# A change to a kernel

A Trainium2 kernel in raw Bass. Each change is traced through the code before it is run; then its result is given, and at the end why.

## The inputs

From the reference program:

~~~python
kernel_name = 'mk_gnn_resnorm_d4_gnn_r8_589de8'
~~~

The reference program's inputs, by name, type and shape:

~~~text
x: float32 [6250, 128]
src: int32 [206250]
dst: int32 [206250]
edge_weight: float32 [206250]
edge_weight1: float32 [206250, 1]
L0_gnn_query_kernel: float32 [128, 128]
L0_gnn_query_bias: float32 [128]
L0_gnn_key_kernel: float32 [128, 128]
L0_gnn_key_bias: float32 [128]
L0_gnn_kernel: float32 [128, 128]
L0_gnn_bias: float32 [128]
L1_gnn_theta_w: float32 [128, 128]
L1_gnn_phi_w: float32 [128, 128]
L1_gnn_fc1_w: float32 [128, 128]
L1_gnn_bn0_g: float32 [128]
L1_gnn_bn0_b: float32 [128]
L1_gnn_bn1_g: float32 [128]
L1_gnn_bn1_b: float32 [128]
L2_gnn_W: float32 [128, 128]
L2_gnn_b: float32 [128]
L2_gnn_gamma: float32 [128]
L2_gnn_beta: float32 [128]
L3_gnn_W1: float32 [128, 128]
L3_gnn_b1: float32 [128]
L3_gnn_W2: float32 [128, 128]
L3_gnn_b2: float32 [128]
~~~

## The kernel

This version passes the check below. Parts that the changes do not touch are left out, as marked.

~~~python
from contextlib import ExitStack
import concourse.bass as bass
from concourse import mybir
F32 = mybir.dt.float32
BF16 = mybir.dt.bfloat16
I32 = mybir.dt.int32
U32 = mybir.dt.uint32
U8 = mybir.dt.uint8
ALU = mybir.AluOpType
ACT = mybir.ActivationFunctionType
AX = mybir.AxisListType.X
P = 128
# ... lines 13 to 15 left out
G = 4
GE = G * P
# ... lines 18 to 24 left out
        self.NB = -(-nodes // P)
        self.NB1 = (self.NB + 2) // 2 * 2
# ... lines 27 to 31 left out
        self.T = -(-s.E // P)
# ... lines 33 to 42 left out
        self.eng, self.sem, self.n = eng, sem, 0
# ... lines 44 to 47 left out
    def go(self, ins):
        self.n += 1
        ins.then_inc(self.sem, 1)
# ... lines 51 to 64 left out
    def sb(name, cols, dt=F32, parts=P):
        return ctx.enter_context(nc.sbuf_tensor(name, [parts, cols], dt))
    def ps(name, cols, dt=F32):
        return ctx.enter_context(nc.psum_tensor(name, [P, cols], dt))
    def sem(name, own=False):
        if own:
            return k["sems"].ctx.enter_context(nc.semaphore(name))
        taken.append(k["sems"].take(name))
        return taken[-1]
# ... lines 74 to 77 left out
        sb, ps, sem = scope(nc, ctx, k)
# ... lines 79 to 98 left out
                c.go(nc.vector.tensor_copy(k["iota_2"][:, :], f2[:, :]))
# ... lines 100 to 108 left out
                c.go(nc.vector.tensor_scalar(k["before"][:, 3 * P:], ff[:, :], col, None, ALU.is_lt))
                c.step(nc.vector.tensor_scalar(k["after"][:, :], ff[:, :], col, None, ALU.is_gt))
# ... lines 111 to 122 left out
def phase_sort_input(nc, s, z, k, a, key_in, other_in, weight_in, tag):
    with ExitStack() as ctx:
        sb, ps, sem = scope(nc, ctx, k)
# ... lines 126 to 139 left out
        cleared, loaded, stored = sem("cleared"), sem("loaded"), sem("stored")
# ... lines 141 to 158 left out
        with nc.Block() as block:
            @block.sync
            def _(sp):
                sp.wait_ge(cleared, 2 if wf is None else 3)
# ... lines 163 to 181 left out
            def _(pool):
                if not z.LT:
                    return
                nc.gpsimd.iota(li[:, :].rearrange("q (c l) -> q c l", l=P), pattern=[[P * P, z.C], [1, P]],
                               base=-z.T * P, channel_multiplier=P).then_inc(loop_iota, 1)
            @block.vector
            def _(dve):
                c = Chain(dve, step)
                nc.vector.memset(ki[:, :], s.PAD).then_inc(cleared, 1)
                nc.vector.memset(oi[:, :], 0).then_inc(cleared, 1)
                if wf is not None:
                    nc.vector.memset(wf[:, :], 0.0).then_inc(cleared, 1)
# ... lines 194 to 234 left out
                if not z.LT:
                    dve.wait_ge(nxt_in, 16)
                    c.step(nc.vector.tensor_tensor(nxt[:, :], nxt[:, :], kf[:, :], ALU.is_lt))
                    nc.vector.tensor_reduce(bad[:, :], nxt[:, :], AX, ALU.add).then_inc(bad_made, 1)
# ... lines 239 to 264 left out
class Histogram:
    def __init__(self, nc, s, k, a, sb, ps, sem, tag):
# ... lines 267 to 270 left out
        self.made = [sem(f"onehot_made{u}") for u in range(2)]
# ... lines 272 to 276 left out
    def vector_half(self, dve, i, u):
# ... lines 278 to 280 left out
        one_hot(self.nc, self.k, self.hi1[u], self.s.NB1, self.a["hi"], t0).then_inc(self.made[u], 1)
# ... lines 282 to 288 left out
    def tensor_half(self, pe, i, u):
        pe.wait_ge(self.made[u], i)
# ... lines 291 to 296 left out
def phase_block_counts(nc, s, z, k, a, tag):
    NB1, W = s.NB1, 16 * s.NB1
    with ExitStack() as ctx:
        sb, ps, sem = scope(nc, ctx, k)
        R = range(2)
# ... lines 302 to 304 left out
        made, used = [sem(f"bc_made{u}") for u in R], [sem(f"bc_used{u}") for u in R]
# ... lines 306 to 308 left out
        def hot(u, t0):
            return nc.vector.tensor_tensor(hi1[u][:, :].rearrange("p (m v t) -> p m v t", m=2, t=8), iota,
                                           a["hi"][:, bass.ds(t0, 16)].rearrange("p (m t) -> p m t", t=8).unsqueeze(2)
                                           .broadcast_to([P, 2, NB1, 8]), ALU.is_equal).then_inc(made[u], 1)
# ... lines 313 to 316 left out
        with nc.Block() as block:
            @block.vector
            def _(dve):
# ... lines 320 to 332 left out
                nc.vector.tensor_reduce(a["in_block"][:, :], tot[:, :].rearrange("p (b t) -> p b t", t=8), AX, ALU.add).then_inc(out, 1)
# ... lines 334 to 336 left out
            def _(pe):
                pe.wait_ge(ready, 2)
                nc.tensor.matmul(tot[:, :], zero_b[:, 0:P], zero_b[:, :], start=True, stop=False)
                with pe.Fori(0, n // 2) as i:
                    for u in R:
                        pe.wait_ge(made[u], i + 1)
                        add(u)
                for u in range(n % 2):
                    pe.wait_ge(made[u], n // 2 + 1)
# ... lines 346 to 372 left out
        sb, ps, sem = scope(nc, ctx, k)
        NB1 = s.NB1
# ... lines 375 to 398 left out
                nc.tensor.matmul(p1[:, NB1:2 * NB1], k["after"][:, :], a["counts"][:, :], start=True, stop=True).then_inc(sums, 1)
# ... lines 400 to 452 left out
                c.step(nc.vector.tensor_copy(L["block"][:, :], pb[0:1, 0:z.NGS]))
def phase_positions(nc, s, z, k, a, tag, counted=None):
    with ExitStack() as ctx:
        sb, ps, sem = scope(nc, ctx, k)
        tally = Histogram(nc, s, k, counted, sb, ps, sem, tag + "c") if counted else None
        NB1 = s.NB1
# ... lines 459 to 464 left out
        sel, base = [sb(f"sel{h}" + tag, 4 * NB1) for h in range(2)], [sb(f"base{h}" + tag, 4) for h in range(2)]
# ... lines 466 to 473 left out
        S = {n: [sem(f"{n}{h}") for h in lots] for n in ("krow_in", "oh_turned", "oh_copied", "looked", "counted", "summed", "pos_ready", "ranked")}
        made = [sem(f"q_made{u}") for u in range(2)]
# ... lines 476 to 482 left out
        with nc.Block() as block:
# ... lines 484 to 491 left out
            def _(dve):
                def build(i, u):
# ... lines 494 to 497 left out
                    one_hot(nc, k, hi1[u], NB1, a["hi"], t0).then_inc(made[u], 1)
# ... lines 499 to 507 left out
                def select(i, h):
                    dve.wait_ge(S["counted"][h], i)
# ... lines 510 to 516 left out
                def total(i, h):
                    v = h % 2
                    dve.wait_ge(S["summed"][h], i * 3 - 2)
                    nc.vector.tensor_reduce(base[v][:, :], sel[v][:, :].rearrange("p (j b) -> p j b", j=4), AX, ALU.add
                                            ).then_inc(S["summed"][h], 1)
# ... lines 522 to 576 left out
            def _(pe):
                with if_needed(pe):
                    if counted:
                        tally.tensor_start()
                    with pe.Fori(1, n + 1) as i:
                        for h in lots:
                            u, v = h // 2, h % 2
                            pe.wait_ge(made[u], i)
# ... lines 585 to 590 left out
                            last.then_inc(S["counted"][h], 1)
# ... lines 592 to 597 left out
                            if counted and v == 1:
                                tally.tensor_half(pe, i, u)
                    if counted:
                        tally.tensor_end()
            @block.scalar
            def _(act):
                with if_needed(act), act.Fori(1, n + 1) as i:
                    for h in lots:
                        act.wait_ge(S["oh_turned"][h], i)
                        nc.scalar.copy(lo1T[h % 2][:, :], tp[h % 2][:, :]).then_inc(S["oh_copied"][h], 1)
def rounds_of(eng, L, z):
    return eng.value_load(L["rounds"][0:1, 0:1], min_val=max(1, z.GMIN // U), max_val=z.NGS // U)
def slow_rounds(eng, L, z):
    return eng.value_load(L["slow"][0:1, 0:1], min_val=1, max_val=z.NGS // U)
# ... lines 612 to 614 left out
def phase_lists(nc, s, z, k, a, L, tag):
    with ExitStack() as ctx:
        sb, ps, sem = scope(nc, ctx, k)
# ... lines 618 to 623 left out
        with nc.Block() as block:
            def load_blocks(eng, first, end, landed):
                def entry(row, b):
                    return eng.value_load(a["block_rows"][0:1, bass.ds(b + row * s.NB1, 1)], min_val=0, max_val=z.rows)
                def load(group, row, n):
                    group = group.with_bounds(min_val=0, max_val=z.NGS - n)
                    row = row.with_bounds(min_val=0, max_val=z.rows)
# ... lines 631 to 658 left out
            def _(dve):
# ... lines 660 to 663 left out
                c.step(nc.vector.tensor_tensor(pgj(L["place"]), r4[:, :, :, 0], base[:, :].unsqueeze(2).broadcast_to([P, z.NGS, G]),
# ... lines 665 to 680 left out
    def sb(name, cols, dt=F32, parts=P):
        return ctx.enter_context(nc.sbuf_tensor(name + tag, [parts, cols], dt))
# ... lines 683 to 691 left out
FIELDS = 5
def pair_hot(nc, out, iota, n, values, pairs):
    return nc.vector.tensor_tensor(out.rearrange("p (q v t) -> p q v t", q=pairs, t=2),
                                   iota[:, 0:2 * n].rearrange("p (v t) -> p v t", t=2).unsqueeze(1).broadcast_to([P, pairs, n, 2]),
                                   values.rearrange("p (q t) -> p q t", t=2).unsqueeze(2).broadcast_to([P, pairs, n, 2]), ALU.is_equal)
def of_pair(out, n, j):
    return out.rearrange("p (q v t) -> p q v t", v=n, t=2)[:, j // 2, :, j % 2]
class Buckets:
# ... lines 700 to 708 left out
        def sb(name, cols, dt=F32, parts=P):
            return ctx.enter_context(nc.sbuf_tensor(name, [parts, cols], dt))
# ... lines 711 to 727 left out
    def windows(self, eng, s):
        return eng.value_load(self.nwin[0:1, 0:1], min_val=s.NB, max_val=self.WM)
    def overs(self, eng, s, b):
        packed = eng.value_load(self.ovpk[0:1, bass.ds(b, 1)], min_val=0, max_val=64 ** self.OV - 1)
        return [((packed >> 6 * j) & 63).with_bounds(min_val=0, max_val=s.NB) for j in range(self.OV)]
    def block(self, eng, s, w):
        return eng.value_load(self.wdb[0:1, bass.ds(w, 1)], min_val=0, max_val=s.NB - 1)
def double_rounds(eng, L, z):
    return ((rounds_of(eng, L, z) + 1) >> 1).with_bounds(min_val=1, max_val=z.NGS // (2 * U))
def phase_bucket_ranks(nc, s, z, k, a, L, B, T):
    C = z.NGS * G
    NB1, FQ, R = s.NB1, FIELDS, 4
    with ExitStack() as ctx:
        sb, ps, sem = scope(nc, ctx, k)
        si, hi_i, lo_i = sb("bk_si", C, I32), sb("bk_hi", C, I32), sb("bk_lo", C, I32)
        sh, pre, eq = sb("bk_sh", C + 32, BF16), sb("bk_pre", C), sb("bk_eq", C)
        rr, rest = sb("bk_rr", C), sb("bk_rest", C)
        same = sb("bk_same", z.NGS)
# ... lines 746 to 759 stand in the diff
        def gq(t, q):
            return t[:, 0:C].rearrange("p (g q t) -> p g q t", q=2, t=2)[:, :, q, :]
        with nc.Block() as block:
            @block.vector
            def _(dve):
                c = Chain(dve, step)
                n = double_rounds(dve, L, z)
                c.step(nc.vector.tensor_copy(si[:, :], L["gather"][:, 0:C]))
                c.go(nc.vector.tensor_single_scalar(hi_i[:, :], si[:, :], 7, ALU.arith_shift_right))
                c.step(nc.vector.tensor_single_scalar(lo_i[:, :], si[:, :], P - 1, ALU.bitwise_and))
                c.go(nc.vector.tensor_copy(sh[:, 0:C], hi_i[:, :]))
                c.go(nc.vector.memset(sh[:, C:], 0.0))
                c.go(nc.vector.memset(same[:, 0:1], 0.0))
# ... lines 773 to 788 stand in the diff
                        else:
                            prev = ro[u][:, NB1:2 * NB1]
                            dve.wait_ge(folded[u], 2 * i + 1)
                        nc.vector.scalar_tensor_tensor(
                            out=ro[u][:, g * 2 * NB1:(g + 1) * 2 * NB1].rearrange("p (c b) -> p c b", c=2),
# ... lines 794 to 811 stand in the diff
                for d in range(1, G):
                    c.step(nc.vector.tensor_tensor(gj(eq)[:, :, d:], gj(sh)[:, :, d:], gj(sh)[:, :, 0:G - d], ALU.is_equal))
                    c.step(nc.vector.tensor_tensor(gj(pre)[:, :, d:], gj(pre)[:, :, d:], gj(eq)[:, :, d:], ALU.add))
                for q in range(2):
                    c.go(nc.vector.tensor_scalar(f5[:, :, q, 0, :], gq(lo_i, q), 1.0, None, ALU.add))
                    c.go(nc.vector.tensor_scalar(f5[:, :, q, 1, :], gq(L["place"], q), 1.0, None, ALU.add))
                    c.step(nc.vector.tensor_copy(f5[:, :, q, 2, :], gq(L["weight"], q)))
                    c.step(nc.vector.tensor_tensor(gq(rest, q), gq(L["weight"], q), f5[:, :, q, 2, :], ALU.subtract))
                    c.step(nc.vector.tensor_copy(f5[:, :, q, 3, :], gq(rest, q)))
# ... lines 821 to 838 stand in the diff
                c.step(nc.vector.tensor_single_scalar(lo_i[:, :], si[:, :], P - 1, ALU.bitwise_and))
                c.go(nc.vector.tensor_copy(T["slot"][:, 0:C], lo_i[:, :]))
                c.go(nc.vector.tensor_copy(rest[:, :], hi_i[:, :]))
                dve.wait_ge(step, c.n)
                c.step(nc.vector.scalar_tensor_tensor(out=T["key"][:, 0:C], in0=rest[:, :], scalar=64.0, in1=sh[:, 0:C],
                                                      op0=ALU.mult, op1=ALU.add))
            @block.tensor
            def _(pe):
                n = double_rounds(pe, L, z)
                with pe.Fori(1, n + 1) as i:
                    for u in range(R):
                        pe.wait_ge(made[u], i)
                        pe.wait_ge(folded[u], 2 * i)
                        for g in range(2):
                            for c, w in enumerate((after_b, ones_b)):
                                for j in range(G):
# ... lines 855 to 883 stand in the diff
    F = 1 + OV
    with ExitStack() as ctx:
        sb, ps, sem = scope(nc, ctx, k)
        ci, ov, inc, m = sb("bt_ci", NB1, I32, NB1), sb("bt_ov", NB1, F32, NB1), sb("bt_inc", NB1, F32, NB1), sb("bt_m", NB1, F32, NB1)
        few, vals, keep, q1 = sb("bt_few", 1, F32, NB1), sb("bt_vals", F, F32, NB1), sb("bt_keep", 1, F32, NB1), sb("bt_q1", 1, F32, NB1)
        blk, dg = sb("bt_blk", OV, F32, NB1), sb("bt_dg", NB1 * (F + OV), F32, NB1)
        rep = ps("bt_rep", NB1 * (F + OV))
        r4 = sb("bt_r4", NB1 * (F + OV))
        xend, xst, xc, adj = sb("bt_xend", NB1), sb("bt_xst", NB1), sb("bt_xc", NB1), sb("bt_adj", NB1)
        idx_i, idx, pk = sb("bt_idx_i", XC, I32), sb("bt_idx", XC), sb("bt_pk", NB1, F32, 1)
        e1, e2 = sb("bt_e1", XC * NB1), sb("bt_e2", XC * NB1)
        got = [sb(f"bt_got{n}", XC) for n in range(5)]
        spans = sb("bt_spans", NB1)
        tab, fl = sb("bt_tab", 96), sb("bt_fl", 2, F32, 1)
        tabT = ps("bt_tabT", P)
        ti, tf = sb("bt_ti", P, I32, 64), sb("bt_tf", P, F32, 32)
        step, idx_made, dg_made, repped, tab_made, turned, rows_made, row_io = (
            sem(x) for x in ("bt_step", "bt_idx", "bt_dg", "bt_rep", "bt_tab", "bt_turned", "bt_rows", "bt_io"))
        kept_in = sem("bt_kept")
        rows = nc.dram_tensor("win_rows", [3, B.XW], F32).ap()
        def by_db(t):
            return t[:, :].unsqueeze(1).broadcast_to([P, XC, NB1])
        def x3(t):
            return t[:, :].rearrange("p (c b) -> p c b", b=NB1)
        with nc.Block() as block:
# ... lines 909 to 913 left out
            def _(dve):
                c = Chain(dve, step)
                cnt = T["count"]
# ... lines 917 to 923 left out
                c.step(nc.vector.tensor_reduce(q1[:, :], ov[:, :], AX, ALU.max))
                c.step(nc.vector.tensor_scalar(keep[:, :], few[:, :], -1.0, 1.0, ALU.mult, ALU.add))
                c.step(nc.vector.tensor_tensor(vals[:, 0:1], q1[:, :], keep[:, :], ALU.mult))
                for q in range(OV):
                    v = vals[:, 1 + q:2 + q]
                    c.step(nc.vector.tensor_scalar(m[:, :], inc[:, :], float(q), None, ALU.is_le))
                    c.step(nc.vector.tensor_reduce(blk[:, q:q + 1], m[:, :], AX, ALU.add))
                    c.step(nc.vector.tensor_tensor(m[:, :], m[:, :], inc[:, :], ALU.mult))
                    c.step(nc.vector.tensor_reduce(q1[:, :], m[:, :], AX, ALU.max))
# ... lines 933 to 937 left out
                ident = k["ident"][0:NB1, 0:NB1].unsqueeze(2)
                d3 = dg[:, :].rearrange("p (b f) -> p b f", f=F + OV)
                c.step(nc.vector.tensor_tensor(d3[:, :, 0:F], ident.broadcast_to([NB1, NB1, F]),
                                               vals[:, :].unsqueeze(1).broadcast_to([NB1, NB1, F]), ALU.mult))
                nc.vector.tensor_tensor(d3[:, :, F:], ident.broadcast_to([NB1, NB1, OV]),
                                        blk[:, :].unsqueeze(1).broadcast_to([NB1, NB1, OV]), ALU.mult).then_inc(dg_made, 1)
# ... lines 944 to 947 left out
                c.go(nc.vector.tensor_copy(T["over"][:, :].rearrange("p (b q) -> p b q", q=OV), v4[:, :, 1:F]))
# ... lines 949 to 976 left out
                by_x = idx[:, :].unsqueeze(2).broadcast_to([P, XC, NB1])
# ... lines 978 to 985 left out
                c.go(nc.vector.tensor_copy(T["wspan"][:, 0:s.NB], spans[0:1, 0:s.NB]))
                for t, v in zip(got, (k["iota_f"], xst, L["gcount"], adj, spans)):
                    c.step(nc.vector.tensor_tensor(x3(e2), x3(e1), v[:, 0:NB1].unsqueeze(1).broadcast_to([P, XC, NB1]), ALU.mult))
                    c.step(nc.vector.tensor_reduce(t[:, :], x3(e2), AX, ALU.add))
# ... lines 990 to 1000 left out
                c.go(nc.vector.memset(T["wcoff"][:, 0:s.NB], 0))
                c.go(nc.vector.memset(B.wdb[:, B.WM:], 0))
                c.step(nc.vector.memset(T["wkey"][:, 0:s.NB], 0.0))
# ... lines 1004 to 1011 left out
            def _(sp):
# ... lines 1013 to 1016 left out
                sp.dma_start(T["wspan"][:, s.NB:], ti[16:16 + XC, :]).then_inc(row_io, 16)
                sp.dma_start(T["wcoff"][:, s.NB:], ti[32:32 + XC, :]).then_inc(row_io, 16)
                sp.dma_start(rows[0:1, :].rearrange("o (c x) -> (o c) x", x=P), tf[0:XC, :]).then_inc(row_io, 16)
                sp.wait_ge(row_io, 64)
                sp.dma_start(T["wkey"][:, s.NB:], rows[0:1, :].broadcast_to([P, B.XW])).then_inc(row_io, 16)
                sp.wait_ge(row_io, 80)
                sp.wait_ge(kept_in, 32)
def phase_bucket_fill(nc, s, z, k, L, B, T):
    NT, OV, FQ = B.AT, B.OV, FIELDS
    with ExitStack() as ctx:
        sb, ps, sem = scope(nc, ctx, k)
# ... lines 1028 to 1037 left out
        def span(eng, w):
            packed = eng.value_load(T["wspan"][0:1, bass.ds(w, 1)], min_val=0, max_val=(1 << 24) - 1)
            b = (packed & 63).with_bounds(min_val=0, max_val=s.NB - 1)
            g0 = ((packed >> 6) & 511).with_bounds(min_val=0, max_val=z.NGS - 1)
            g1 = (packed >> 15).with_bounds(min_val=1, max_val=z.NGS)
            off = eng.value_load(T["wcoff"][0:1, bass.ds(w, 1)], min_val=0, max_val=1 << 20)
            return b, g0, g1, off
        with nc.Block() as block:
            @block.vector
            def _(dve):
# ... lines 1048 to 1052 left out
                with dve.Fori(0, nw) as w:
                    b, g0, g1, off = span(dve, w)
                    nc.vector.tensor_scalar(cur[:, 0:s.NB], cur_iota[:, :], T["wkey"][:, bass.ds(w, 1)], None, ALU.add).then_inc(key_set, 1)
                    nc.vector.scalar_tensor_tensor(out=cur[:, s.NB:], in0=T["wkey"][:, bass.ds(w, 1)].broadcast_to([P, OV]), scalar=4096.0,
                                                   in1=T["over"][:, bass.ds(b * OV, OV)], op0=ALU.mult, op1=ALU.add).then_inc(key_set, 1)
                    dve.wait_ge(key_set, w * 2 + 2)
                    dve.sem_inc(keyed, 1)
                    with dve.Fori(g0, g1) as g:
# ... lines 1061 to 1070 left out
                        nc.vector.tensor_tensor(spread_[:, bass.ds(half * SP_, SP_)].rearrange("p (x v t) -> p x v t", v=NT, t=2),
                                                here.rearrange("p (q y) -> p q y", q=2).unsqueeze(2).broadcast_to([P, 2, FQ, NT * 2]),
                                                T["fields"][:, bass.ds(g * FQ * G, FQ * G)].rearrange("p (x t) -> p x t", t=2)
                                                .unsqueeze(2).broadcast_to([P, 2 * FQ, NT, 2]), ALU.mult).then_inc(spread_made, 1)
# ... lines 1075 to 1093 left out
            def _(act):
                nw = B.windows(act, s)
                act.sem_inc(listed, 1)
                with act.Fori(0, nw) as w:
                    act.wait_ge(win_done, w + 1)
                    act.wait_ge(stored, w * 16 + 16)
                    nc.scalar.copy(lst[:, :], acc[:, :]).then_inc(listed, 1)
# ... lines 1101 to 1139 left out
def phase_spmm(nc, s, k, B, table, width, acc, weighted, tag):
    NQ, AT, OV, FG = B.NQ, B.AT, B.OV, FIELDS * G
    R = Ring(NQ, 4)
    with ExitStack() as ctx:
        sb, ps, sem = scope(nc, ctx, k)
        lst = sb("sp_lst" + tag, 2 * B.cols, BF16)
        oh = [sb(f"sp_oh{r}" + tag, 8 * P, BF16) for r in range(R.size)]
        ohw = [sb(f"sp_ohw{r}" + tag, 3 * G * P, BF16) for r in range(R.size)] if weighted else None
        adj = [sb(f"sp_adj{r}" + tag, G * P, F32 if weighted else BF16) for r in range(R.size)]
        over, total = sb("sp_over" + tag, OV * width, F32 if weighted else BF16), sb("sp_total" + tag, width)
# ... lines 1150 to 1152 left out
        lists_free, lists_go, lists_ready, over_set, gathered, total_free, cleared, added, add_go = (
            sem("sp_" + x) for x in ("lists_free", "lists_go", "lists_ready", "over_set", "gathered", "total_free", "cleared", "added", "add_go"))
# ... lines 1155 to 1157 left out
        with nc.Block() as block:
# ... lines 1159 to 1162 left out
            def _(dve):
                nw = B.windows(dve, s)
                nc.vector.memset(acc[:, :], 0.0).then_inc(cleared, 1)
                dve.sem_inc(lists_free, 2)
                with dve.Fori(0, nw) as w:
                    at = (w & 1) * B.cols
                    dve.wait_ge(lists_ready, w + 1)
                    def pair(q):
                        r = R.slot(q)
                        dve.wait_ge(adj_made[r], R.before(w, q) + 1)
                        pair_one_hot(nc, k, oh[r], lst, at + q * FG, B.held(q) // 2).then_inc(paired[r] if weighted else oh_made[r], 1)
# ... lines 1174 to 1227 left out
            def _(act):
# ... lines 1229 to 1231 left out
                with act.Fori(0, nw) as w:
                    for q in range(NQ):
# ... lines 1234 to 1236 left out
                        nc.scalar.copy(adj[r][:, 0:B.held(q) * P], aps[r][:, 0:B.held(q) * P]).then_inc(adj_copied[r], 1)
# ... lines 1238 to 1240 left out
                    nc.scalar.copy(total[:, :], out[:, :]).then_inc(gathered, 1)
            @block.gpsimd
            def _(pool):
                nw = B.windows(pool, s)
                r = R.slot(last_q)
                pool.wait_ge(cleared, 1)
# ... lines 1247 to 1267 left out
def load_piece(B, eng, w, n, buf, landed, rows=None):
# ... lines 1269 to 1280 left out
def phase_bucket_sort(nc, s, k, B):
    NT, AT, NQ, FQ, RC = B.NT, B.AT, B.NQ, FIELDS, B.raw_cols
    R = Ring(NQ, 2)
    with ExitStack() as ctx:
        sb, ps, sem = scope(nc, ctx, k)
        lin = sb("bs_lin", 2 * RC, BF16)
        srow, sel = sb("bs_srow", P, BF16, AT + 1), sb("bs_sel", AT * P, BF16, AT + 1)
# ... lines 1288 to 1290 left out
        oh = [sb(f"bs_oh{r}", GE, BF16) for r in range(R.size)]
# ... lines 1292 to 1307 left out
        with nc.Block() as block:
# ... lines 1309 to 1384 left out
            def _(act):
# ... lines 1386 to 1388 left out
                with act.Fori(0, nw) as w:
                    act.wait_ge(turned, w + 1)
                    nc.scalar.copy(srow[0:AT, :], stp[0:AT, :]).then_inc(srow_set, 1)
                    for q in range(NQ):
# ... lines 1393 to 1395 left out
                        nc.scalar.copy(rk[r][:, 0:B.held(q)], rps[r][:, 0:B.held(q)]).then_inc(rk_set[r], 1)
# ... lines 1397 to 1400 left out
                    nc.scalar.copy(sd[:, :].rearrange("p (f q j) -> p f q j", f=2, j=G), fields[:, 0:2]).then_inc(sd_set, 1)
# ... lines 1402 to 1408 left out
                    nc.scalar.copy(rows[:, :], rtp[0:2 * NT, :]).then_inc(rows_set, 1)
                    nc.scalar.copy(rows8[:, :], rtp[0:2 * NT, :]).then_inc(rows_set, 1)
            @block.vector
            def _(dve):
# ... lines 1413 to 1431 left out
                with dve.Fori(0, nw) as w:
# ... lines 1433 to 1436 left out
                    for q in range(NQ + 1):
# ... lines 1438 to 1446 left out
                        if q >= 1:
# ... lines 1448 to 1451 left out
                            pair_hot(nc, oh[r][:, 0:B.held(p) * P], k["iota_2"], P, rk[r][:, 0:B.held(p)], B.held(p) // 2).then_inc(oh_made[r], 1)
# ... lines 1453 to 1464 left out
        sb, ps, sem = scope(nc, ctx, k)
# ... lines 1466 to 1473 left out
    F, R = weights.shape[1], 3
    with ExitStack() as ctx:
        sb, ps, sem = scope(nc, ctx, k)
# ... lines 1477 to 1521 left out
def phase_parts(nc, s, k, src, rest, parts, pairs=()):
    with ExitStack() as ctx:
        sb, ps, sem = scope(nc, ctx, k)
        step, stored = sem("parts_step"), sem("parts_stored")
        made, less = ([sem(f"parts_{x}{u}") for u in range(2)] for x in ("made", "less"))
        p4 = parts[:, :].rearrange("p (b c f) -> p b c f", c=3, f=D)
        at = [slice(0, s.NB1 // 2), slice(s.NB1 // 2, s.NB1)]
        def cast(copy, u, c):
            return copy(p4[:, at[u], c, :], blocks(rest if c else src)[:, at[u], :]).then_inc(made[u], 1)
        with nc.Block() as block:
# ... lines 1532 to 1536 left out
            def _(dve):
                def lessen(u, c):
                    dve.wait_ge(made[u], c + 1)
# ... lines 1540 to 1548 left out
                for u in range(2):
                    dve.wait_ge(made[u], 3)
# ... lines 1551 to 1563 left out
        sb, ps, sem = scope(nc, ctx, k)
# ... lines 1565 to 1575 left out
        sb, ps, sem = scope(nc, ctx, k)
# ... lines 1577 to 1603 left out
        sb, ps, sem = scope(nc, ctx, k)
# ... lines 1605 to 1616 left out
def phase_scores(nc, s, k, B, QP, KP):
    NQ, NT, OV, TW = B.NQ, B.NT, B.OV, 3 * D
# ... lines 1619 to 1622 left out
    with ExitStack() as ctx:
        sb, ps, sem = scope(nc, ctx, k)
# ... lines 1625 to 1635 left out
        rows_go, kb_set, over_set, cleared = (sem("s_" + x) for x in ("rows_go", "kb_set", "over_set", "cleared"))
# ... lines 1637 to 1643 left out
        with nc.Block() as block:
# ... lines 1645 to 1685 left out
            def _(dve):
                nw = B.windows(dve, s)
                nc.vector.memset(att[:, :], 0.0).then_inc(cleared, 1)
                nc.vector.tensor_scalar(minus[:, :], k["iota1_p"][:, :], -1.0, None, ALU.mult).then_inc(cleared, 1)
                dve.wait_ge(cleared, 2)
# ... lines 1691 to 1714 left out
                with dve.Fori(0, nw) as w:
                    half = (w & 1) * (NT * H)
                    dve.wait_ge(att_stored, w * 32 + 32)
                    for q in range(NQ):
# ... lines 1719 to 1729 left out
                        nc.vector.tensor_reduce(att[:, bass.ds(half, NT * H)].rearrange("p (j q h) -> p q j h", j=G, h=H)[:, q, 0:n],
                                                prod[x][:, 0:n * D].rearrange("p (j h d) -> p j h d", j=n, d=HD), AX, ALU.add).then_inc(summed[x], 1)
# ... lines 1732 to 1758 left out
            def _(act):
                act.wait_ge(cleared, 2)
                act.sem_inc(act_made, 1)
                with act.Fori(0, B.windows(act, s)) as w:
                    for q in range(NQ):
# ... lines 1764 to 1773 left out
                        nc.scalar.copy(qs[x][:, 0:B.held(q) * D], qps[x][:, 0:B.held(q) * D]).then_inc(q_copied[x], 1)
# ... lines 1775 to 1777 left out
def phase_maxima(nc, s, k, B, most):
    NQ, NT, OV = B.NQ, B.NT, B.OV
    W, HQ = NT * H, NQ * H
    R = Ring(NQ, 4)
    with ExitStack() as ctx:
        sb, ps, sem = scope(nc, ctx, k)
# ... lines 1784 to 1786 left out
        oh = [sb(f"x_oh{r}", GE, BF16) for r in range(R.size)]
        tps, bps, mps = ps("x_tps", GE), ps("x_bps", W), ps("x_mps", W)
        ins, att_in = sem("x_in", own=True), sem("x_att_in", own=True)
        free, go, turned, scanned, back, split, maxed = (
            sem("x_" + x) for x in ("free", "go", "turned", "scanned", "back", "split", "maxed"))
        oh_made, used = ([sem(f"x_{x}{r}") for r in range(R.size)] for x in ("oh_made", "used"))
        with nc.Block() as block:
# ... lines 1794 to 1845 left out
            def _(dve):
# ... lines 1847 to 1860 left out
                with dve.Fori(0, B.windows(dve, s)) as w:
                    half = w & 1
                    def hot(q):
                        r = R.slot(q)
                        dve.wait_ge(used[r], R.before(w, q) + 1)
                        pair_hot(nc, oh[r][:, 0:B.held(q) * P], k["iota1_2"], P, ends[:, bass.ds(half * NT + q * G, B.held(q))], B.held(q) // 2).then_inc(oh_made[r], 1)
# ... lines 1867 to 1888 left out
            def _(act):
                r_last = R.slot(NQ - 1)
                with act.Fori(0, B.windows(act, s)) as w:
                    act.wait_ge(back, w + 2)
                    act.wait_ge(used[r_last], R.done(w, r_last) + 1)
                    nc.scalar.copy(parts[0][:, :], bps[:, :]).then_inc(split, 1)
                    act.wait_ge(split, w * 5 + 3)
                    nc.scalar.copy(parts[1][:, :], rest[:, :]).then_inc(split, 1)
                    act.wait_ge(split, w * 5 + 5)
                    nc.scalar.copy(parts[2][:, :], rest[:, :]).then_inc(split, 1)
# ... lines 1899 to 1901 left out
        sb, ps, sem = scope(nc, ctx, k)
# ... lines 1903 to 1925 left out
def phase_messages(nc, s, k, B, VP, mparts, acc):
    NQ, NT, OV, TW, M = B.NQ, B.NT, B.OV, 3 * D, D + H
# ... lines 1928 to 1932 left out
    with ExitStack() as ctx:
        sb, ps, sem = scope(nc, ctx, k)
# ... lines 1935 to 1937 left out
        oh, diff, msg, sums = ([sb(f"m_{x}{r}", n) for r in range(X.size)] for x, n in
# ... lines 1939 to 1946 left out
        lists_free, go, vb_set, turned, added, add_go = (sem("m_" + x) for x in ("lists_free", "go", "vb_set", "turned", "added", "add_go"))
# ... lines 1948 to 1951 left out
        with nc.Block() as block:
# ... lines 1953 to 1973 left out
            def _(dve):
# ... lines 1975 to 1994 left out
                with dve.Fori(0, B.windows(dve, s)) as w:
# ... lines 1996 to 2006 left out
                    for q in range(NQ):
# ... lines 2008 to 2013 left out
                        nc.vector.tensor_tensor(m4[:, :, 0:D].rearrange("p j (h d) -> p j h d", h=H),
                                                vps[x][:, 0:n * D].rearrange("p (j h d) -> p j h d", j=n, h=H),
                                                m4[:, :, D:].unsqueeze(3).broadcast_to([P, n, H, HD]), ALU.mult).then_inc(msg_made[x], 1)
# ... lines 2017 to 2080 left out
            def _(act):
# ... lines 2082 to 2092 left out
                with act.Fori(0, B.windows(act, s)) as w:
# ... lines 2094 to 2099 left out
                    def cast(q):
# ... lines 2101 to 2103 left out
                        nc.scalar.copy(oh[x][:, 0:B.held(q) * P], ops[:, 0:B.held(q) * P]).then_inc(oh_made[x], 1)
# ... lines 2105 to 2152 left out
        sb, ps, sem = scope(nc, ctx, k)
# ... lines 2154 to 2171 left out
def phase_edge_tiles(nc, s, k, B, PP, RP, e_tiles, stats):
    NQ, NT, OV, TW = B.NQ, B.NT, B.OV, 3 * D
# ... lines 2174 to 2177 left out
    with ExitStack() as ctx:
        sb, ps, sem = scope(nc, ctx, k)
# ... lines 2180 to 2186 left out
        go, over_set, cleared, store_go = (sem("t_" + x) for x in ("go", "over_set", "cleared", "store_go"))
        oht_made = [sem(f"t_oht_made{r}") for r in range(O.size)]
        e_made, e_copied, stat, stored = ([sem(f"t_{x}{r}") for r in range(X.size)] for x in ("e_made", "e_copied", "stat", "stored"))
        with nc.Block() as block:
# ... lines 2191 to 2218 left out
            def _(dve):
                nc.vector.memset(stats[:, :], 0.0).then_inc(cleared, 1)
                dve.wait_ge(cleared, 1)
# ... lines 2222 to 2265 left out
            def _(act):
# ... lines 2267 to 2269 left out
                with act.Fori(0, n) as w:
                    for q in range(NQ):
# ... lines 2272 to 2276 left out
                        nc.scalar.copy(es[x][:, 0:m], eps[x][:, 0:m]).then_inc(e_copied[x], 1)
# ... lines 2278 to 2283 left out
def phase_fc_tiles(nc, s, k, B, fcT, sc, sh, e_tiles, stats, empty):
    NQ = B.NQ
    X, I = Ring(NQ, 4, True), Ring(NQ, 8)
    R = range(X.size)
    a0 = max(X.uses)
    with ExitStack() as ctx:
        sb, ps, sem = scope(nc, ctx, k)
# ... lines 2291 to 2294 left out
        go, cleared, r0_made, empty_made, empty_out = (sem("g_" + x) for x in ("go", "cleared", "r0_made", "empty_made", "empty_out"))
        with nc.Block() as block:
# ... lines 2297 to 2309 left out
            def _(act):
                nc.scalar.activation(r0[:, :], sh, ACT.Relu).then_inc(r0_made, 1)
                for u in R:
                    act.sem_inc(z_made[u], 1)
                with act.Fori(0, fast_windows(act, s, B)) as w:
                    for q in range(NQ):
# ... lines 2316 to 2320 left out
                        nc.scalar.activation(act_t[x][:, 0:m], ein[i][:, 0:m], ACT.Relu, bias=sh, scale=sc).then_inc(a_made[x], 1)
# ... lines 2322 to 2333 left out
            def _(dve):
                nc.vector.memset(stats[:, :], 0.0).then_inc(cleared, 1)
                dve.wait_ge(cleared, 1)
# ... lines 2337 to 2345 left out
def phase_out_tiles(nc, s, k, B, fcs, shrow, sc, sh, e_tiles, acc, counts):
# ... lines 2347 to 2349 left out
    R = range(X.size)
    last_q = NQ - 1
    with ExitStack() as ctx:
        sb, ps, sem = scope(nc, ctx, k)
        ein, act_t, zs, oh = ([sb(f"u_{x}{u}", GE) for u in R] for x in ("e", "a", "z", "oh"))
# ... lines 2355 to 2358 left out
        lists_free, lists_go, lists_ready, placed, copied, go, cleared = (
            sem("u_" + x) for x in ("lists_free", "lists_go", "lists_ready", "placed", "copied", "go", "cleared"))
        e_in, a_made, z_made, z_shifted, z_relu, oh_made, summed = (
            [sem(f"u_{x}{u}") for u in R] for x in ("e_in", "a_made", "z_made", "z_shifted", "z_relu", "oh_made", "summed"))
        with nc.Block() as block:
# ... lines 2364 to 2383 left out
            def _(act):
# ... lines 2385 to 2387 left out
                def normalise(w, q):
# ... lines 2389 to 2392 left out
                    nc.scalar.activation(act_t[x][:, 0:m], ein[x][:, 0:m], ACT.Relu, bias=sh, scale=sc).then_inc(a_made[x], 1)
# ... lines 2394 to 2402 left out
                act.wait_ge(cleared, 2 + X.size)
                with act.Fori(0, fast_windows(act, s, B)) as w:
# ... lines 2405 to 2413 left out
                    nc.scalar.copy(counts[:, bass.ds(w, 1)], sps[:, D:]).then_inc(copied, 1)
# ... lines 2415 to 2444 left out
            def _(dve):
                nc.vector.memset(acc[:, :], 0.0).then_inc(cleared, 1)
                nc.vector.memset(counts[:, :], 0.0).then_inc(cleared, 1)
                for u in R:
                    nc.vector.memset(zr[u][:, :].rearrange("p (j c) -> p j c", c=D1)[:, :, D:], 1.0).then_inc(cleared, 1)
# ... lines 2450 to 2471 left out
def phase_edge_sums(nc, s, z, k, L, PP, table, e_dram, stats, kept):
    with ExitStack() as ctx:
        sb, ps, sem = scope(nc, ctx, k)
        R = range(U)
        row = [sb(f"e_row{u}", G * D) for u in R]
        oh = [sb(f"e_oh{u}", G * P, BF16) for u in R]
# ... lines 2478 to 2483 left out
        S = {n: [sem(f"e_{n}{u}") for u in R] for n in
             ("idx_set", "oh_made", "oh_turned", "oh_copied", "e_made", "e_copied", "e_free", "stored", "stat")}
        go, loaded = sem("e_go"), sem("e_loaded")
        place, gather = sb("e_place", z.NGS * G), sb("e_gather", (z.NGS + U) * G, U32)
        with nc.Block() as block:
# ... lines 2489 to 2544 left out
            def _(act):
# ... lines 2546 to 2548 left out
                with act.Fori(1, n + 1) as i:
                    for u in R:
                        act.wait_ge(S["oh_turned"][u], i + 1)
                        nc.scalar.copy(ohT[u][:, :], tps[u % 2][:, :]).then_inc(S["oh_copied"][u], 1)
                    for u in R:
# ... lines 2554 to 2556 left out
                        nc.scalar.copy(es[u][:, :], eps[u][:, :]).then_inc(S["e_copied"][u], 1)
# ... lines 2558 to 2570 left out
        sb, ps, sem = scope(nc, ctx, k)
# ... lines 2572 to 2610 left out
def phase_fc_stats(nc, s, z, k, L, fcT, sc, sh, e_dram, stats):
    with ExitStack() as ctx:
        sb, ps, sem = scope(nc, ctx, k)
        R = range(U)
# ... lines 2615 to 2617 left out
        S = {n: [sem(f"f_{n}{u}") for u in R] for n in ("e_in", "a_made", "z_made", "stat")}
        with nc.Block() as block:
# ... lines 2620 to 2629 left out
            def _(act):
# ... lines 2631 to 2633 left out
                with act.Fori(1, n + 1) as i:
                    for u in R:
                        act.wait_ge(S["e_in"][u], i * 16)
                        act.wait_ge(S["z_made"][u], i)
                        nc.scalar.activation(act_t[u][:, :], ein[u][:, :], ACT.Relu, bias=sh, scale=sc).then_inc(S["a_made"][u], 1)
# ... lines 2639 to 2655 left out
def phase_fc_weights(nc, s, k, fc, sc, sh, fcs, shrow):
    with ExitStack() as ctx:
        sb, ps, sem = scope(nc, ctx, k)
        t, dg = sb("w_t", D), sb("w_dg", D)
        p1, p2 = ps("w_p1", D), ps("w_p2", D)
        step, made, done = sem("w_step"), sem("w_made"), sem("w_done")
        with nc.Block() as block:
            @block.vector
            def _(dve):
                c = Chain(dve, step)
                nc.vector.tensor_scalar(t[:, :], fc[:, :], sc, None, ALU.mult).then_inc(made, 1)
                nc.vector.tensor_scalar(dg[:, :], k["ident"][:, :], sh, None, ALU.mult).then_inc(made, 1)
# ... lines 2668 to 2673 left out
            def _(pe):
                pe.wait_ge(made, 2)
                nc.tensor.transpose(p1[:, :], t[:, :], k["ident"][:, :]).then_inc(done, 1)
                nc.tensor.matmul(p2[:, :], k["ones"][:, :], dg[:, :], start=True, stop=True).then_inc(done, 1)
def phase_edge_out(nc, s, z, k, L, fcs, shrow, sc, sh, e_dram, acc, counts, kept):
    D1 = D + 1
    with ExitStack() as ctx:
        sb, ps, sem = scope(nc, ctx, k)
        R = range(U)
# ... lines 2683 to 2686 left out
        oh = [sb(f"o_oh{u}", G * P) for u in R]
# ... lines 2688 to 2690 left out
        S = {n: [sem(f"o_{n}{u}") for u in R] for n in ("e_in", "a_made", "z_made", "z_shifted", "z_relu", "oh_made", "summed", "copied")}
        chain, add_go, loaded = sem("o_chain"), sem("o_add_go"), sem("o_loaded")
        place = sb("o_place", z.NGS * G)
        with nc.Block() as block:
# ... lines 2695 to 2705 left out
            def _(act):
# ... lines 2707 to 2709 left out
                def normalise(i):
                    for u in R:
                        act.wait_ge(S["e_in"][u], i * 16)
                        act.wait_ge(S["z_made"][u], i)
                        nc.scalar.activation(act_t[u][:, :], ein[u][:, :], ACT.Relu, bias=sh, scale=sc).then_inc(S["a_made"][u], 1)
# ... lines 2715 to 2792 left out
        sb, ps, sem = scope(nc, ctx, k)
# ... lines 2794 to 2808 left out
        sb, ps, sem = scope(nc, ctx, k)
# ... lines 2810 to 2825 left out
        sb, ps, sem = scope(nc, ctx, k)
# ... lines 2827 to 2878 left out
        sb, ps, sem = scope(nc, ctx, k)
# ... lines 2880 to 2885 left out
def phase_turn(nc, k, pairs, tag):
    with ExitStack() as ctx:
        sb, ps, sem = scope(nc, ctx, k)
        tp = ps("t_tp" + tag, len(pairs) * P)
        diff = [sb(f"t_diff{n}" + tag, P) for n in range(len(pairs))]
        made, turned, out = sem("t_made"), sem("t_turned"), sem("t_out")
        with nc.Block() as block:
            @block.vector
            def _(dve):
                for n, (dst, src, minus) in enumerate(pairs):
                    if minus is None:
                        nc.vector.tensor_copy(diff[n][:, :], src[:, :]).then_inc(made, 1)
                    else:
                        nc.vector.tensor_tensor(diff[n][:, :], src[:, :], minus[:, :], ALU.subtract).then_inc(made, 1)
# ... lines 2900 to 2909 left out
def gnn_kernel(nc, x, src, dst, edge_weight, q_w, q_b, k_w, k_b, v_w, att_bias, theta, phi, fc1, g0, b0, g1, b1,
# ... lines 2911 to 2920 left out
    with ExitStack() as top:
# ... lines 2922 to 2928 left out
        L = dict(rounds=tile(top, "rounds_d", 1, I32), block=tile(top, "block_d", zd.NGS, I32, 1), counts=tile(top, "counts_d", s.NB1),
                 gstart=tile(top, "gstart", s.NB1), gcount=tile(top, "gcount", s.NB1), grow=tile(top, "grow", s.NB1, I32, 1))
# ... lines 2931 to 2939 left out
        L.update(slow=tile(top, "slow_rounds", 1, I32, 1), paths=tile(top, "paths", 2))
        kept = (dram("kept_place", [P, zd.NGS * G]), nc.dram_tensor("kept_gather", [P, (zd.NGS + U) * G], U32).ap())
        with ExitStack() as c0:
            C = zd.NGS * G
            L.update(place=tile(c0, "place_d", C), gather=tile(c0, "gather_d", (zd.NGS + U) * G, U32), weight=tile(c0, "weight_d", C))
            phase_lists(nc, s, zd, k, by_dst, L, "_d")
            T = dict(fields=tile(c0, "b_fields", C * FIELDS, BF16), slot=tile(c0, "b_slot", C, BF16), key=tile(c0, "b_key", C),
                     count=tile(c0, "b_count", s.NB1, F32, s.NB1), over=tile(c0, "b_over", s.NB1 * B.OV),
# ... lines 2948 to 3032 left out
        sb, ps, sem = scope(nc, ctx, k)
# ... lines 3034 to 3041 left out
        sb, ps, sem = scope(nc, ctx, k)
# ... lines 3043 to 3074 left out
~~~

## The check

Each version is built for the chip and then run in the instruction-level simulator with its race detector on. The run must end, and the outputs must be finite and agree with the reference within bounds. A version can fail by a data race, a semaphore race, a deadlock, NaN or inf, wrong values, a read of memory that it has not written, or a refusal by the build. The simulator fills memory that was never written with NaN and refuses most reads of bytes that still belong to an earlier tile.

## Change 1, to the kernel above

~~~diff
--- before.py
+++ after.py
@@ -746,14 +746,13 @@
         after_b, ones_b = sb("bk_after", P, BF16), sb("bk_ones", P, BF16)
         oh = [sb(f"bk_oh{u}", 8 * NB1, BF16) for u in range(R)]
         ro = [sb(f"bk_ro{u}", 4 * NB1) for u in range(R)]
-        sel = [sb(f"bk_sel{u}", 8 * NB1) for u in range(2)]
-        crow = [sb(f"bk_crow{e}", NB1 * NB1, F32, 1) for e in range(2)]
+        sel = [sb(f"bk_sel{u}", 8 * NB1) for u in range(R)]
+        crow = sb("bk_crow", NB1 * NB1, F32, 1)
         rt = [ps(f"bk_rt{u}", 4 * NB1) for u in range(R)]
         step, cleared, cnt_in = sem("bk_step"), sem("bk_cleared"), sem("bk_cnt_in")
         made, ranked, folded = ([sem(f"bk_{n}{u}") for u in range(R)] for n in ("made", "ranked", "folded"))
-        counted, count_go = [sem(f"bk_counted{e}") for e in range(2)], [sem(f"bk_count_go{e}") for e in range(2)]
-        merged = sem("bk_merged")
-        chosen = [sem(f"bk_chosen{u}") for u in range(2)]
+        counted, count_go = sem("bk_counted"), sem("bk_count_go")
+        chosen, totalled = ([sem(f"bk_{n}{u}") for u in range(R)] for n in ("chosen", "totalled"))
         f5 = T["fields"][:, :].rearrange("p (g q f t) -> p g q f t", q=2, f=FQ, t=2)
         def gj(t):
             return t[:, 0:C].rearrange("p (g j) -> p g j", j=G)
@@ -773,16 +772,16 @@
                 c.go(nc.vector.tensor_tensor(same[:, 1:], a["gblock"][:, 1:], a["gblock"][:, 0:z.NGS - 1], ALU.is_equal))
                 c.go(nc.vector.tensor_copy(after_b[:, :], k["after"][:, :]))
                 c.go(nc.vector.tensor_copy(ones_b[:, :], k["ones"][:, :]))
-                c.go(nc.vector.memset(crow[0][:, :], 0.0))
-                c.go(nc.vector.memset(crow[1][:, :], 0.0))
+                c.go(nc.vector.memset(crow[:, :], 0.0))
                 c.step(nc.vector.memset(ro[R - 1][:, :], 0.0))
-                dve.sem_inc(cleared, 2)
+                dve.sem_inc(cleared, 1)
                 def build(i, u):
                     pair_hot(nc, oh[u % R][:, :], k["iota_2"], NB1, sh[:, bass.ds((i - 1) * 16 + u * 8, 8)], 4).then_inc(made[u % R], 1)
                 def fold(i, u):
                     g0 = (i - 1) * 8 + u * 2
                     dve.wait_ge(ranked[u], i)
-                    dve.wait_ge(counted[u % 2], 4 * i + u // 2 * 2 + 2)
+                    dve.wait_ge(counted, 8 * i + 2 * u + 2)
+                    dve.wait_ge(folded[(u - 1) % R], 2 * i + (2 if u else 0))
                     for g in range(2):
                         if g == 0:
                             prev = ro[(u - 1) % R][:, 3 * NB1:4 * NB1]
@@ -794,18 +793,13 @@
                             in0=prev.unsqueeze(1).broadcast_to([P, 2, NB1]), scalar=same[:, bass.ds(g0 + g, 1)],
                             in1=rt[u][:, g * 2 * NB1:(g + 1) * 2 * NB1].rearrange("p (c b) -> p c b", c=2),
                             op0=ALU.mult, op1=ALU.add).then_inc(folded[u], 1)
-                def choose(i, u):
-                    dve.wait_ge(folded[u], 2 * i + 2)
-                    nc.vector.tensor_tensor(
-                        sel[u % 2][:, :].rearrange("p (g t b) -> p g t b", g=2, t=G),
-                        ro[u][:, :].rearrange("p (g c b) -> p g c b", g=2, c=2)[:, :, 0, :].unsqueeze(2).broadcast_to([P, 2, G, NB1]),
-                        oh[u][:, :].rearrange("p (q b t) -> p q t b", q=4, t=2), ALU.mult).then_inc(chosen[u % 2], 1)
                 def total(i, u):
-                    dve.wait_ge(chosen[u % 2], 4 * i - 3 + 2 * (u // 2))
-                    nc.vector.tensor_reduce(rr[:, bass.ds((i - 1) * 32 + u * 8, 8)], sel[u % 2][:, :].rearrange("p (t b) -> p t b", b=NB1),
-                                            AX, ALU.add).then_inc(chosen[u % 2], 1)
+                    dve.wait_ge(chosen[u], i)
+                    nc.vector.tensor_reduce(rr[:, bass.ds((i - 1) * 32 + u * 8, 8)], sel[u][:, :].rearrange("p (t b) -> p t b", b=NB1),
+                                            AX, ALU.add).then_inc(totalled[u], 1)
                 for u in range(R):
                     dve.sem_inc(folded[u], 2)
+                    dve.sem_inc(totalled[u], 1)
                     pair_hot(nc, oh[u][:, :], k["iota_2"], NB1, sh[:, u * 8:u * 8 + 8], 4).then_inc(made[u], 1)
                 c.go(nc.vector.memset(rr[:, :], 0.0))
                 c.go(nc.vector.memset(pre[:, :], 0.0))
@@ -821,18 +815,14 @@
                     c.step(nc.vector.tensor_tensor(gq(rest, q), gq(rest, q), f5[:, :, q, 3, :], ALU.subtract))
                     c.step(nc.vector.tensor_copy(f5[:, :, q, 4, :], gq(rest, q)))
                 with dve.Fori(1, n + 1) as i:
-                    for u in range(R):
-                        fold(i, u)
+                    for u in range(R + 1):
+                        if u < R:
+                            fold(i, u)
                         if u > 0:
                             total(i, u - 1)
                             pair_hot(nc, oh[u - 1][:, :], k["iota_2"], NB1, sh[:, bass.ds(i * 32 + (u - 1) * 8, 8)], 4).then_inc(made[u - 1], 1)
-                        choose(i, u)
-                    total(i, R - 1)
-                    pair_hot(nc, oh[R - 1][:, :], k["iota_2"], NB1, sh[:, bass.ds(i * 32 + (R - 1) * 8, 8)], 4).then_inc(made[R - 1], 1)
-                for e in range(2):
-                    dve.wait_ge(counted[e], 4 * n + 8)
-                nc.vector.tensor_tensor(crow[0][:, :], crow[0][:, :], crow[1][:, :], ALU.max).then_inc(merged, 1)
-                dve.wait_ge(chosen[1], n * 4)
+                for u in range(R):
+                    dve.wait_ge(totalled[u], n + 1)
                 c.step(nc.vector.tensor_tensor(rr[:, :], rr[:, :], pre[:, :], ALU.add))
                 c.step(nc.vector.tensor_copy(si[:, :], rr[:, :]))
                 c.go(nc.vector.tensor_single_scalar(hi_i[:, :], si[:, :], 7, ALU.arith_shift_right))
@@ -855,29 +845,36 @@
                                     last = nc.tensor.matmul(rt[u][:, (2 * g + c) * NB1:(2 * g + c + 1) * NB1], w[:, :],
                                                             of_pair(oh[u][:, :], NB1, g * G + j), start=(j == 0), stop=(j == G - 1))
                         last.then_inc(ranked[u], 1)
-            def keep_counts(eng, copy, e):
-                n = double_rounds(eng, L, z)
-                eng.sem_inc(counted[e], 8)
-                eng.wait_ge(cleared, 2)
-                with eng.Fori(1, n + 1) as i:
-                    for u in range(e, R, 2):
-                        bs = [eng.value_load(L["block"][0:1, bass.ds((i - 1) * 8 + u * 2 + g, 1)], min_val=0, max_val=s.NB) for g in range(2)]
-                        eng.wait_ge(folded[u], 2 * i + 2)
-                        for g in range(2):
-                            eng.wait_ge(counted[e], 4 * i + 4 + u // 2 * 2 + g)
-                            eng.sem_inc(count_go[e], 1)
-                            copy(crow[e][:, bass.ds(bs[g] * NB1, NB1)], ro[u][0:1, (2 * g + 1) * NB1:(2 * g + 2) * NB1]).then_inc(counted[e], 1)
             @block.scalar
             def _(act):
-                keep_counts(act, nc.scalar.copy, 0)
+                n = double_rounds(act, L, z)
+                act.sem_inc(counted, 16)
+                act.wait_ge(cleared, 1)
+                with act.Fori(1, n + 1) as i:
+                    for u in range(R):
+                        bs = [act.value_load(L["block"][0:1, bass.ds((i - 1) * 8 + u * 2 + g, 1)], min_val=0, max_val=s.NB) for g in range(2)]
+                        act.wait_ge(folded[u], 2 * i + 2)
+                        for g in range(2):
+                            act.wait_ge(counted, 8 * i + 8 + u * 2 + g)
+                            act.sem_inc(count_go, 1)
+                            nc.scalar.copy(crow[:, bass.ds(bs[g] * NB1, NB1)], ro[u][0:1, (2 * g + 1) * NB1:(2 * g + 2) * NB1]).then_inc(counted, 1)
             @block.gpsimd
             def _(pool):
-                keep_counts(pool, nc.gpsimd.tensor_copy, 1)
+                n = double_rounds(pool, L, z)
+                with pool.Fori(1, n + 1) as i:
+                    for u in range(R):
+                        pool.wait_ge(folded[u], 2 * i + 2)
+                        pool.wait_ge(totalled[u], i)
+                        nc.gpsimd.tensor_tensor(
+                            sel[u][:, :].rearrange("p (g t b) -> p g t b", g=2, t=G),
+                            ro[u][:, :].rearrange("p (g c b) -> p g c b", g=2, c=2)[:, :, 0, :].unsqueeze(2).broadcast_to([P, 2, G, NB1]),
+                            oh[u][:, :].rearrange("p (q b t) -> p q t b", q=4, t=2), ALU.mult).then_inc(chosen[u], 1)
             @block.sync
             def _(sp):
-                sp.wait_ge(merged, 1)
+                n = double_rounds(sp, L, z)
+                sp.wait_ge(counted, 8 * n + 16)
                 sp.sem_inc(cleared, 1)
-                sp.dma_start(T["count"][:, :], crow[0][:, :]).then_inc(cnt_in, 16)
+                sp.dma_start(T["count"][:, :], crow[:, :]).then_inc(cnt_in, 16)
                 sp.wait_ge(cnt_in, 16)
 def phase_bucket_tables(nc, s, z, k, a, L, B, T, kept):
     NB1, OV, XC = s.NB1, B.OV, B.XC
~~~

### Trace

1. The hunks in order.
   - Declarations: `sel` goes from 2 to 4 buffers of 8·NB1 fp32. `crow` goes from two rows to one. `counted`/`count_go` become single semaphores, `merged` goes, and `chosen`/`totalled` come in fours.
   - DVE start: one `crow` memset, and `cleared` raised by 1.
   - `fold`: new count in the `counted` wait, plus a new wait on `folded[(u - 1) % R]`.
   - `choose` leaves DVE; `total` now waits `chosen[u]` and raises `totalled[u]`; `totalled` is seeded with 1.
   - Main loop: runs over `range(R + 1)`; the tail waits on `totalled`.
   - ScalarE: all count copies. GpSimd: the multiply into `sel`. SP: waits `counted` directly.

2. The `counted` arithmetic. ScalarE seeds 16. Trip i, unit u, copy g waits `8 * i + 8 + u * 2 + g`.
   - Trip 1: u=0 waits 16, then 17; u=3 waits 22, then 23; the trip ends at 24.
   - Trip 2 starts with a wait for 24. In general the value before copy (i,u,g) is 16+8(i-1)+2u+g, which equals the wait.
   - After n trips it is 16+8n, and SP waits `8 * n + 16`.

   Only ScalarE raises this semaphore, and each copy waits for the one before it, so no other increment can stand in.

3. Can `fold` overwrite `ro[u]` while ScalarE still copies from it? `fold(i,u)` waits `8 * i + 2 * u + 2`. Unit u of trip i-1 finishes at 16+8(i-2)+2u+2 = 8i+2u+2, the same number. For i=2, u=0 both give 18. In trip 1 the waits are 10 to 16, met by the seed, and nothing has been copied yet. Equality closes it.

4. Can `fold` overwrite `ro[u]` while GpSimd still multiplies from it? The pool raises `chosen[u]` once a trip, after its read. DVE runs `dve.wait_ge(chosen[u], i)` inside `total(i, u)`, in the same trip. `fold(i+1,u)` comes later in the DVE stream, so the wait has been passed by then. For u=3, `total(i, 3)` is reached at loop index 4, before trip i+1. This is ordered.

5. Does the removed `choose` take a needed wait with it? It held `dve.wait_ge(folded[u], 2 * i + 2)`, which also ordered the next fold's read of `ro[u-1]`. The new line `dve.wait_ge(folded[(u - 1) % R], 2 * i + (2 if u else 0))` replaces it. `folded` starts at 2 and gains 2 per trip.
   - fold(1,0) needs folded[3] ≥ 2: the seed, and `ro[R - 1]` was zeroed by a `c.step`.
   - fold(1,1) needs folded[0] ≥ 4: both halves of fold(1,0).
   - fold(2,0) needs folded[3] ≥ 4: both halves of fold(1,3).

   Inside a fold, g=1 still waits `2 * i + 1`. An earlier fold reading `ro[u]` as `prev` is finished before fold(i+1,u) by this same chain. The lost wait has been made good.

6. The `sel[u]` handover. The pool waits `totalled[u]` ≥ i, and the seed gives 1 for trip 1. `total(i,u)` brings it to i+1. So the write of trip 2 needs 2, which means `total(1,u)` has read. `total(i,u)` waits `chosen[u]` ≥ i, which is exactly i writes. There is one increment a trip on each side, with a single engine raising each semaphore.

7. Could `oh[u]` be rebuilt under a reader? `pair_hot(... oh[u - 1] ...)` follows `total(i, u - 1)` (GpSimd done) and follows `fold(i, u - 1)`, which waited `ranked` ≥ i (TensorE done). In the other direction, GpSimd reads `oh[u]` only after folded[u] ≥ 2i+2. That follows `ranked[u]`, which follows TensorE's wait on `made[u]`, so the one-hot data is complete. No gap here.

8. TensorE writes `rt[u]` in trip i after `folded[u]` ≥ 2i, meaning both reads of trip i-1 are done. Trip 1 uses the seed. The PSUM banks are untouched by the new engine: the pool's operands are `sel`, `ro` and `oh`, all from `sb`, so the Trainium skill's rule that GpSimd cannot access PSUM is kept.

9. Is there a cycle? Trip 1: fold(1,0) runs, then fold(1,1), then total(1,0) waits for the pool. The pool needs folded[0] ≥ 4 and totalled[0] ≥ 1, both present. The pool's units go 0,1,2,3, the order in which DVE asks for them. Trip 2's fold(2,0) needs ranked[0] ≥ 2, which needs made[0] = 2 from the `pair_hot` after total(1,0), and counted ≥ 18, which needs folded[0] ≥ 4. Every wait points to earlier work. The last trip asks nothing of trip n+1.

10. `crow`. DVE clears it with `c.go`, and the following `c.step` ends before `dve.sem_inc(cleared, 1)`; ScalarE waits 1. SP's own increment of `cleared` comes after counted ≥ 8n+16, after ScalarE has passed its wait, so it cannot satisfy that wait. The largest index is NB·NB1+NB1; NB1 = (NB+2)//2·2 ≥ NB+1, so it fits in NB1². In values, a block's row is overwritten by later groups of that block in order, and the running count only grows, so the last one is what the maximum of the two rows gave.

11. Is the moved multiply legal on GpSimd? It has three free dims, fp32 by bf16 into fp32, in the same views that `choose` gave to DVE, where they built with shapes [P,2,4,NB1] and [P,4,2,NB1]. The skill says GpSimd's ordinary elementwise path computes in fp32, so integer counts times 0 or 1 stay exact; it does not list a ban on mixed dtypes. Each Q7 core works on its own 16 partitions and the operands need no others. A small build doubt stays.

12. Tail. `totalled[u]` ≥ n+1 for all four: seed 1 plus n. All `rr` slices are then written before the add. The `memset` of `rr` precedes the loop with several `c.step` in between. The last slice ends at n·32 ≤ C, and `sh` has 32 spare columns for the look-ahead.

13. Space and semaphores. `sel` adds 64·NB1 bytes per partition; one `crow` of 4·NB1² bytes leaves, so growth is at most small. Semaphores in the phase go from 22 to 25, while `phase_positions` takes eight names times `lots`, plus more. The taker's code is left out.

14. Weighing. No fault was found on any schedule. The riskiest new access is GpSimd's read of `ro[u]` and `oh[u]` beside DVE's rewriting of both; `dve.wait_ge(chosen[u], i)` in `total` closes it. What remains is the build's treatment of the mixed-dtype GpSimd multiply. The version is expected to pass.

Verdict before the run: it passes the check (chance of passing: 91 in 100).

### Result

The version passed the check. It also gave the right result on a Trainium2 chip.

## Why change 1 passed

A near version failed with a data race:

~~~text
RaceCondition: Single-core race (core 0)
READ(bk_ro0) without proper synchronization with prior op WRITE(bk_ro0) which is DVE instruction #257, but this READ is only synchronized with DVE instructions through #256.
[cut]
~~~

From that version to this one:

~~~diff
--- before.py
+++ after.py
@@ -782,4 +782,5 @@
                     dve.wait_ge(ranked[u], i)
                     dve.wait_ge(counted, 8 * i + 2 * u + 2)
+                    dve.wait_ge(folded[(u - 1) % R], 2 * i + (2 if u else 0))
                     for g in range(2):
                         if g == 0:
~~~

`fold(i, u)` takes `prev = ro[(u - 1) % R][:, 3 * NB1:4 * NB1]`, which the preceding fold's second `scalar_tensor_tensor` writes on the same VectorE queue. The old kernel ordered that read through `choose(i, u)`, whose `dve.wait_ge(folded[u], 2 * i + 2)` stood between consecutive folds. The change moves the multiply to GpSimd, and that wait leaves DVE with it.

The added `dve.wait_ge(folded[(u - 1) % R], 2 * i + (2 if u else 0))` restores the order. `folded` is seeded with 2 and gains 2 a trip, so fold(1,1) waits for `folded[0]` at 4, after both writes to `ro[0]`. fold(2,0) waits for `folded[3]` at 4.

The near version lacks exactly this line. Its message has a read of `bk_ro0` synchronized only through DVE #256, while #257 wrote it. Likely #256 and #257 are the two halves of fold(1,0), the first covered by `dve.wait_ge(folded[u], 2 * i + 1)`, and the reader is fold(1,1).

The deciding rule is that queue order does not make a read after a write on VectorE safe. The message enforces it, and the Trainium skill's VectorE page states it: the DRAIN gives no such safety. The passing version also ran correctly on a chip; the near version on a chip is not run.

The trace in hindsight. The forecast was right. Step 5 decided it: it found the wait lost with `choose`, named its replacement and recounted 2, 4 and 4 correctly. Step 14 ranked GpSimd's read of `ro[u]` and `oh[u]` as riskiest, while the near version broke at the read step 5 had closed. The result settles step 11's doubt: the build accepted the mixed-dtype GpSimd multiply. It also settles step 13, since space and semaphores sufficed. Step 13 leaned on the unprinted semaphore taker, and step 12's bound n·32 ≤ C on the unprinted value of `U`.

To carry over. When a VectorE instruction moves to another engine, list the waits that stood before it and check whether a later VectorE read of an earlier VectorE write depended on one, since queue order alone does not protect that read.
